# Score and value PSUM banks redistributed, a second rotary buffer, and a later background schedule for the projections

A Trainium2 kernel in raw Bass, reviewed for correctness before it was run.

## The reference

~~~python
import numpy as np
import jax
import jax.numpy as jnp
def _softmax(x, axis=-1):
    return jax.nn.softmax(x, axis=axis)
def _gelu(x):
    return jax.nn.gelu(x, approximate=True)
def _silu(x):
    return jax.nn.silu(x)
def _sigmoid(x):
    return jax.nn.sigmoid(x)
def _layernorm(x, axis=-1, eps=1e-05):
    m = jnp.mean(x, axis=axis, keepdims=True)
    v = jnp.var(x, axis=axis, keepdims=True)
    return (x - m) / jnp.sqrt(v + eps)
def _scatter_add(tgt, idx, src, axis=0):
    return tgt.at[idx].add(src)
def _segment_sum(src, seg, n):
    return jax.ops.segment_sum(src, seg, n)
kernel_name = 'mk_seq_postln_d1_jaxref_r4_859797'
def setup_inputs(seed: int=0):
    np.random.seed(seed)
    _w = jnp.asarray
    def _L0_attn_setup():
        import jax, jax.numpy as jnp
        import numpy as np
        B, T, D = (2, 512, 512)
        HQ, HKV = (32, 8)
        HD = D // HQ
        G = HQ // HKV
        ROPE_BASE = 10000.0
        def _rope(q, k):
            t, d = (q.shape[2], q.shape[3])
            inv_freq = 1.0 / ROPE_BASE ** (jnp.arange(0, d, 2, dtype=jnp.float32) / d)
            ang = jnp.arange(t, dtype=jnp.float32)[:, None] * inv_freq[None, :]
            cos = jnp.concatenate([jnp.cos(ang), jnp.cos(ang)], axis=-1)[None, None]
            sin = jnp.concatenate([jnp.sin(ang), jnp.sin(ang)], axis=-1)[None, None]
            def rot_half(x):
                x1, x2 = jnp.split(x, 2, axis=-1)
                return jnp.concatenate([-x2, x1], axis=-1)
            return (q * cos + rot_half(q) * sin, k * cos + rot_half(k) * sin)
        key = jax.random.key(seed)
        ks = jax.random.split(key, 5)
        s = 0.02
        x = jax.random.normal(ks[0], (B, T, D), dtype=jnp.float32)
        Wq = jax.random.normal(ks[1], (D, D), dtype=jnp.float32) * s
        Wk = jax.random.normal(ks[2], (HKV * HD, D), dtype=jnp.float32) * s
        Wv = jax.random.normal(ks[3], (HKV * HD, D), dtype=jnp.float32) * s
        Wo = jax.random.normal(ks[4], (D, D), dtype=jnp.float32) * s
        return {'x': x, 'Wq': Wq, 'bq': jnp.zeros((D,), jnp.float32), 'Wk': Wk, 'bk': jnp.zeros((HKV * HD,), jnp.float32), 'Wv': Wv, 'bv': jnp.zeros((HKV * HD,), jnp.float32), 'Wo': Wo, 'bo': jnp.zeros((D,), jnp.float32)}
    _L0_attn_in = _L0_attn_setup()
    def _L0_ffn_setup():
        import jax, jax.numpy as jnp
        import numpy as np
        HIDDEN = 512
        INTER = 1408
        B, S = (2, 512)
        def _ternary(key, shape):
            return jax.random.randint(key, shape, -1, 2).astype(jnp.float32)
        key = jax.random.key(seed)
        ks = jax.random.split(key, 7)
        x = jax.random.normal(ks[0], (B, S, HIDDEN), dtype=jnp.float32)
        gate_w = _ternary(ks[1], (INTER, HIDDEN))
        up_w = _ternary(ks[2], (INTER, HIDDEN))
        down_w = _ternary(ks[3], (HIDDEN, INTER))
        gate_s = jax.random.uniform(ks[4], (INTER,), minval=0.01, maxval=0.1, dtype=jnp.float32)
        up_s = jax.random.uniform(ks[5], (INTER,), minval=0.01, maxval=0.1, dtype=jnp.float32)
        down_s = jax.random.uniform(ks[6], (HIDDEN,), minval=0.01, maxval=0.1, dtype=jnp.float32)
        return {'x': x, 'gate_w': gate_w, 'up_w': up_w, 'down_w': down_w, 'gate_s': gate_s, 'up_s': up_s, 'down_s': down_s}
    _L0_ffn_in = _L0_ffn_setup()
    _d = {'L0_attn_x': _L0_attn_in['x'], 'L0_attn_Wq': _L0_attn_in['Wq'], 'L0_attn_bq': _L0_attn_in['bq'], 'L0_attn_Wk': _L0_attn_in['Wk'], 'L0_attn_bk': _L0_attn_in['bk'], 'L0_attn_Wv': _L0_attn_in['Wv'], 'L0_attn_bv': _L0_attn_in['bv'], 'L0_attn_Wo': _L0_attn_in['Wo'], 'L0_attn_bo': _L0_attn_in['bo'], 'L0_ffn_gate_w': _L0_ffn_in['gate_w'], 'L0_ffn_up_w': _L0_ffn_in['up_w'], 'L0_ffn_down_w': _L0_ffn_in['down_w'], 'L0_ffn_gate_s': _L0_ffn_in['gate_s'], 'L0_ffn_up_s': _L0_ffn_in['up_s'], 'L0_ffn_down_s': _L0_ffn_in['down_s']}
    _x0 = _d['L0_attn_x']
    _d['L0_attn_x'] = jax.random.normal(jax.random.fold_in(jax.random.key(seed), 1), (2, 1024, 512), dtype=_x0.dtype)
    del _x0
    return _d
def reference(L0_attn_x, L0_attn_Wq, L0_attn_bq, L0_attn_Wk, L0_attn_bk, L0_attn_Wv, L0_attn_bv, L0_attn_Wo, L0_attn_bo, L0_ffn_gate_w, L0_ffn_up_w, L0_ffn_down_w, L0_ffn_gate_s, L0_ffn_up_s, L0_ffn_down_s):
    def _L0_attn_ref(x, Wq, bq, Wk, bk, Wv, bv, Wo, bo):
        import jax, jax.numpy as jnp
        import numpy as np
        B, T, D = (2, 512, 512)
        HQ, HKV = (32, 8)
        HD = D // HQ
        G = HQ // HKV
        ROPE_BASE = 10000.0
        def _rope(q, k):
            t, d = (q.shape[2], q.shape[3])
            inv_freq = 1.0 / ROPE_BASE ** (jnp.arange(0, d, 2, dtype=jnp.float32) / d)
            ang = jnp.arange(t, dtype=jnp.float32)[:, None] * inv_freq[None, :]
            cos = jnp.concatenate([jnp.cos(ang), jnp.cos(ang)], axis=-1)[None, None]
            sin = jnp.concatenate([jnp.sin(ang), jnp.sin(ang)], axis=-1)[None, None]
            def rot_half(x):
                x1, x2 = jnp.split(x, 2, axis=-1)
                return jnp.concatenate([-x2, x1], axis=-1)
            return (q * cos + rot_half(q) * sin, k * cos + rot_half(k) * sin)
        b, t, _ = x.shape
        Q = (x @ Wq.T + bq).reshape(b, t, HQ, HD).transpose(0, 2, 1, 3)
        K = (x @ Wk.T + bk).reshape(b, t, HKV, HD).transpose(0, 2, 1, 3)
        V = (x @ Wv.T + bv).reshape(b, t, HKV, HD).transpose(0, 2, 1, 3)
        Q, K = _rope(Q, K)
        K = jnp.repeat(K, G, axis=1)
        V = jnp.repeat(V, G, axis=1)
        scores = jnp.einsum('bhqd,bhkd->bhqk', Q, K) / np.sqrt(HD).astype(np.float32)
        w = jax.nn.softmax(scores, axis=-1)
        attn = jnp.einsum('bhqk,bhkd->bhqd', w, V)
        out = attn.transpose(0, 2, 1, 3).reshape(b, t, D)
        return out @ Wo.T + bo
    def _L0_ffn_ref(x, gate_w, up_w, down_w, gate_s, up_s, down_s):
        import jax, jax.numpy as jnp
        import numpy as np
        HIDDEN = 512
        INTER = 1408
        B, S = (2, 512)
        def _ternary(key, shape):
            return jax.random.randint(key, shape, -1, 2).astype(jnp.float32)
        b, s, h = x.shape
        xf = x.reshape(b * s, h)
        g = jnp.einsum('th,ih->ti', xf, gate_w) * gate_s
        u = jnp.einsum('th,ih->ti', xf, up_w) * up_s
        hdn = jax.nn.silu(g) * u
        out = jnp.einsum('ti,hi->th', hdn, down_w) * down_s
        return out.reshape(b, s, -1)
    x = L0_attn_x
    x = _layernorm(x + _L0_attn_ref(x, L0_attn_Wq, L0_attn_bq, L0_attn_Wk, L0_attn_bk, L0_attn_Wv, L0_attn_bv, L0_attn_Wo, L0_attn_bo), axis=-1)
    x = _layernorm(x + _L0_ffn_ref(x, L0_ffn_gate_w, L0_ffn_up_w, L0_ffn_down_w, L0_ffn_gate_s, L0_ffn_up_s, L0_ffn_down_s), axis=-1)
    return x
_drawn_inputs = setup_inputs
def setup_inputs(seed=0):
    import zlib
    import numpy as np
    out = dict(_drawn_inputs(seed))
    spreads = {'L0_attn_bq': (0.0, 0.8),
     'L0_attn_bk': (0.0, 0.8),
     'L0_attn_bv': (0.0, 0.1),
     'L0_attn_bo': (0.0, 0.1)}
    factors = {'L0_attn_Wq': 8.0, 'L0_attn_Wk': 8.0, 'L0_attn_Wv': 6.824}
    for name, (base, spread) in spreads.items():
        noise = np.random.default_rng([zlib.crc32(name.encode()), seed]).standard_normal(out[name].shape)
        drawn = base * np.exp(spread * noise) if base else spread * noise
        out[name] = jnp.asarray(drawn.astype(out[name].dtype))
    for name, factor in factors.items():
        out[name] = (out[name] * factor).astype(out[name].dtype)
    return out
~~~

## The kernel before

This version passed the check below.

~~~python
from contextlib import ExitStack
import numpy as np
import concourse.bass as bass
import concourse.mybir as mybir
F32 = mybir.dt.float32
BF16 = mybir.dt.bfloat16
ALU = mybir.AluOpType
ACT = mybir.ActivationFunctionType
AX = mybir.AxisListType
B, T, D = 2, 1024, 512
NKV, HD, F = 8, 16, 1408
KT = D // 128
FI = F // 128
NG = B * NKV
LEAD = 3
NP_ = 8
QPART = (0, 0, 0, 1, 1, 2)
KPART = (0, 1, 2, 0, 1, 0)
class Count:
    def __init__(self, sem):
        self.sem, self.v = sem, 0
    def add(self, n=1):
        self.v += n
        return (self, self.v)
    def now(self):
        return (self, self.v)
class Queue:
    def __init__(self):
        self.items, self.seen = [], {}
    def wait(self, *points):
        for c, v in points:
            if v > self.seen.get(c, 0):
                self.seen[c] = v
                self.items.append(lambda e, c=c, v=v: e.wait_ge(c.sem, v))
    def do(self, fn, c=None, n=1):
        if c is None:
            self.items.append(fn)
            return None
        self.items.append(lambda e: fn(e).then_inc(c.sem, n))
        return c.add(n)
    def run(self, e):
        for f in self.items:
            f(e)
def post_ln_layer(nc, xT_d, x_d, wqk_d, wv_d, bqk_d, bv_d, wo_d, bo_d, wg_d, wu_d, wd_d, gs_d, us_d, ds_d,
                  cos_d, sin_d, id_d, out_d):
    mscr = nc.dram_tensor("mscr", [2, 96, 128], BF16, kind="Internal").ap()
    pscr = nc.dram_tensor("pscr", [3, 3, 128, 1024], BF16, kind="Internal").ap()
    vscr = nc.dram_tensor("vscr", [8, 256, 1024], F32, kind="Internal").ap()
    rscr = nc.dram_tensor("rscr", [8, 8, 1024], F32, kind="Internal").ap()
    with ExitStack() as ctx:
        def sb(name, shape, dt=F32):
            return ctx.enter_context(nc.sbuf_tensor(name, shape, dt))
        def count(name):
            return Count(ctx.enter_context(nc.semaphore(name)))
        wo = sb("wo", [128, KT, 512])
        x1a = sb("x1a", [128, 8, 512])
        bo = sb("bo", [128, 512])
        ds = sb("ds", [128, 512])
        bv = sb("bv", [128, 128])
        bqk = sb("bqk", [128, 5])
        gs = sb("gs", [128, FI])
        us = sb("us", [128, FI])
        ident = sb("ident", [128, 128])
        identb = sb("identb", [128, 128], BF16)
        half = sb("half", [128, 8])
        st = sb("st", [128, 2, 6])
        mv = sb("mv", [128, 2, 2])
        ve = sb("ve", [128, 2, 2])
        nmx = sb("nmx", [128, 2, 32])
        rmx = sb("rmx", [128, 2, 32])
        mp = sb("mp", [128, 2, 96], BF16)
        mrow = sb("mrow", [96, 2, 128], BF16)
        dn = sb("dn", [128, 64])
        rn = sb("rn", [128, 64])
        A = sb("A", [128, 17152])
        wqk = A[:, 0:2560].rearrange("p (m k c) -> p m k c", m=5, k=KT)
        wv = A[:, 2560:3072].rearrange("p (k c) -> p k c", k=KT)
        xT = A[:, 3072:7168].rearrange("p (h k t) -> p h k t", h=2, k=KT)
        cosT = A[:, 7168:8192]
        sinT = A[:, 8192:9216]
        qraw = [A[:, 9216 + 1024 * i:10240 + 1024 * i] for i in range(2)]
        qrot = A[:, 11264:12288]
        QTp = [A[:, 12288 + 1536 * i:13824 + 1536 * i].bitcast(BF16).rearrange("p (a t) -> p a t", a=3)
               for i in range(2)]
        KTp = A[:, 15360:16896].bitcast(BF16).rearrange("p (a t) -> p a t", a=3)
        wg = A[:, 0:5632].rearrange("p (i k c) -> p i k c", i=FI, k=KT)
        wu = A[:, 5632:11264].rearrange("p (i k c) -> p i k c", i=FI, k=KT)
        wd = A[:, 11264:16896].rearrange("p (i c) -> p i c", i=FI)
        NB_ = 7680 + 512 * NP_ + 2208 + 1024 + 6144 + 1024
        Bn = sb("Bn", [128, NB_])
        o = 0
        Qt, Kt = [], []
        for i in range(3):
            Qt.append(Bn[:, o:o + 2048].bitcast(BF16).rearrange("p (g t) -> p g t", g=4))
            Kt.append(Bn[:, o + 2048:o + 2560].bitcast(BF16))
            o += 2560
        Pb = [Bn[:, o + 512 * i:o + 512 * i + 512] for i in range(NP_)]
        o += 512 * NP_
        Vflat = Bn[:, o:o + 2208]
        Vp = Bn[:, o:o + 2176].rearrange("p (b t v c) -> p b t v c", b=B, t=8, v=NKV)
        vo = o
        o += 2208
        pvs = [Bn[:, o + 512 * i:o + 512 * i + 512] for i in range(2)]
        o += 1024
        AT = [Bn[:, o + 1024 * i:o + 1024 * i + 1024] for i in range(6)]
        o += 6144
        RB = Bn[:, o:o + 1024]
        o += 1024
        assert o == NB_
        x1T = Bn[:, 0:8192].rearrange("p (b k t) -> p b k t", b=4, k=KT)
        fo = 8192
        sg = [Bn[:, fo + 512 * i:fo + 512 * i + 512] for i in range(2)]
        hT = [Bn[:, fo + 1024 + 512 * i:fo + 1536 + 512 * i] for i in range(3)]
        zz = [Bn[:, fo + 2560 + 512 * i:fo + 3072 + 512 * i] for i in range(4)]
        x1b = sb("x1b", [128, 8, 512])
        PSA = ctx.enter_context(nc.psum_tensor("PSA", [128, 4, 512], F32))
        PS2 = ctx.enter_context(nc.psum_tensor("PS2", [128, 2, 512], F32))
        PV = ctx.enter_context(nc.psum_tensor("PV", [128, 2, 512], F32))
        sp, pe, act, dve, pool = (Queue() for _ in range(5))
        def load(dst, src, name, q=sp):
            c = count(name)
            return q.do(lambda e: e.dma_start(dst, src), c, 16)
        r_wqk = [None] * 5
        r_xT = [[None, None], [None, None]]
        r_wqk[4] = load(wqk[:, 4], wqk_d[:, 4], "l_wk")
        r_xT[0][0] = load(xT[:, 0], xT_d[0, 0], "l_xT0")
        r_xT[0][1] = load(xT[:, 1], xT_d[0, 1], "l_xT1")
        r_bqk = load(bqk[:, :], bqk_d, "l_bqk")
        r_cos = load(cosT, cos_d, "l_cos")
        r_sin = load(sinT, sin_d, "l_sin")
        r_wqk[0] = load(wqk[:, 0], wqk_d[:, 0], "l_wq0")
        r_wv = load(wv, wv_d, "l_wv")
        r_bv = load(bv[:, :], bv_d, "l_bv")
        r_id = load(ident[:, :], id_d, "l_id2")
        for m in (1, 2, 3):
            r_wqk[m] = load(wqk[:, m], wqk_d[:, m], f"l_wq{m}")
        r_wo = load(wo[:, :, :], wo_d, "l_wo")
        r_bo = load(bo[:, :], bo_d, "l_bo")
        r_ds = load(ds[:, :], ds_d, "l_ds")
        r_gs = load(gs[:, :], gs_d, "l_gs")
        r_us = load(us[:, :], us_d, "l_us")
        c_x = [count(f"l_x{b}") for b in range(B)]
        r_x = [sp.do(lambda e: e.dma_start(x1a[:, :, :], x_d[0]), c_x[0], 16),
               sp.do(lambda e: e.dma_start(x1b[:, :, :], x_d[1]), c_x[1], 16)]
        x1 = [x1a[:, :, :], x1b[:, :, :]]
        c_cst = count("c_cst")
        dve.do(lambda e: e.memset(Vflat, 1.0), c_cst)
        for i in range(3):
            dve.do(lambda e, i=i: e.memset(Kt[i][96:99, :], 1.0), c_cst)
        r_cst = dve.do(lambda e: e.memset(half[:, :], -0.5), c_cst)
        c_idb = count("c_idb")
        act.wait(r_id)
        r_idb = act.do(lambda e: e.copy(identb[:, :], ident[:, :]), c_idb)
        c_xb = count("c_xb")
        r_xb = []
        def add_bo(b):
            pool.wait(r_x[b], r_bo)
            for t in range(8):
                v = pool.do(lambda e, t=t: e.tensor_tensor(x1[b][:, t, :], x1[b][:, t, :], bo[:, :], ALU.add), c_xb)
            r_xb.append(v)
        c_fill = count("c_fill")
        c_rel = [count("c_rel0"), count("c_rel1")]
        ring = [0]
        def slot():
            s = ring[0] % 2
            ring[0] += 1
            pe.wait(c_rel[s].now())
            return s, PSA[:, 2 * s:2 * s + 2, :]
        c_ev = count("c_ev")
        c_rot = count("c_rot")
        c_rp = count("c_rp")
        c_hm = count("c_hm")
        c_lp = count("c_lp")
        c_rep = [count(f"c_rep{i}") for i in range(3)]
        c_v = count("c_v")
        qn = [0]
        free_raw = [(), ()]
        free_rot = [()]
        free_parts = {0: [], 1: [], "k": []}
        free_scr = [[], [], []]
        c_parts = [count(f"c_parts{i}") for i in range(3)]
        r_parts = {}
        last_xT = {}
        def project(b, m, fast):
            s, ps = slot()
            pe.wait(r_wqk[m])
            for h in range(2):
                pe.wait(r_xT[b][h])
                for k in range(KT):
                    last = h == 1 and k == KT - 1
                    r = pe.do(lambda e, h=h, k=k: e.matmul(ps[:, h, :], wqk[:, m, k, :], xT[:, h, k, :],
                                                           start=(k == 0), stop=(k == KT - 1)),
                              c_fill if last else None)
            last_xT[b] = r
            i = qn[0] % 2
            qn[0] += 1
            raw = qraw[i]
            act.wait(r, r_bqk, *free_raw[i])
            r_ev = act.do(lambda e: e.activation(raw.rearrange("p (a t) -> p a t", a=2), ps, ACT.Identity,
                                                 bias=bqk[:, m:m + 1]), c_rel[s])
            sp.wait(r_ev, *free_rot[0])
            sp.do(lambda e: e.dma_start(qrot[0:64, :], raw[64:128, :]), c_rot, 16)
            r_rot = sp.do(lambda e: e.dma_start(qrot[64:128, :], raw[0:64, :]), c_rot, 16)
            q = dve if fast else pool
            q.wait(r_ev, r_rot, r_cos, r_sin)
            q.do(lambda e: e.tensor_tensor(raw, raw, cosT, ALU.mult), c_rp)
            r = q.do(lambda e: e.tensor_tensor(qrot, qrot, sinT, ALU.mult), c_rp)
            q.wait(r)
            r = q.do(lambda e: e.tensor_tensor(raw, raw, qrot, ALU.add), c_rp)
            key = "k" if m == 4 else m % 2
            dst = KTp if m == 4 else QTp[m % 2]
            yield
            act.wait(r, *free_parts[key])
            free_parts[key] = []
            r = act.do(lambda e: e.copy(dst[:, 0, :], raw), c_hm)
            yield
            dve.wait(r)
            r = dve.do(lambda e: e.tensor_tensor(qrot, raw, dst[:, 0, :], ALU.subtract), c_lp)
            free_raw[i] = (r,)
            yield
            act.wait(r)
            r = act.do(lambda e: e.copy(dst[:, 1, :], qrot), c_hm)
            yield
            dve.wait(r)
            r = dve.do(lambda e: e.tensor_tensor(dst[:, 2, :], qrot, dst[:, 1, :], ALU.subtract), c_lp)
            free_rot[0] = (r,)
            d = 2 if m == 4 else m % 2
            sp.wait(r, *free_scr[d])
            free_scr[d] = []
            r_parts[b, m] = sp.do(lambda e: e.dma_start(pscr[d].rearrange("a p t -> p a t"), dst), c_parts[d], 16)
            free_parts[key] = [r_parts[b, m]]
        def values(b):
            s, ps = slot()
            pe.wait(r_wv)
            for t in range(8):
                pe.wait(r_xT[b][t // 4])
                for k in range(KT):
                    last = t == 7 and k == KT - 1
                    r = pe.do(lambda e, t=t, k=k: e.matmul(
                        ps[:, t // 4, 128 * (t % 4):128 * (t % 4) + 128],
                        xT[:, t // 4, k, 128 * (t % 4):128 * (t % 4) + 128], wv[:, k, :],
                        start=(k == 0), stop=(k == KT - 1)), c_fill if last else None)
            last_xT[b] = r
            dve.wait(r, r_bv, r_cst)
            for h in range(2):
                dve.do(lambda e, h=h: e.tensor_tensor(
                    Vp[:, b, 4 * h:4 * h + 4, :, 0:HD],
                    ps[:, h, :].rearrange("p (t v c) -> p t v c", t=4, v=NKV),
                    bv[:, :].rearrange("p (o v c) -> p o v c", o=1, v=NKV).to_broadcast([128, 4, NKV, HD]),
                    ALU.add), c_v if h == 0 else c_rel[s])
            return c_rel[s].now()
        c_mr = [count(f"c_mr{i}") for i in range(3)]
        r_s2last = {}
        r_rep = {}
        def gather(n):
            b, kv = divmod(n, NKV)
            i = n % 3
            if n >= 3:
                sp.wait(r_s2last[n - 3])
            sp.wait(r_parts[b, 4])
            h0 = 4 * (kv % 2)
            ks = pscr[2].rearrange("a (r h) t -> a r h t", h=8)[:, :, kv, :]
            qs = pscr[(kv // 2) % 2].rearrange("a (r h) t -> a r h t", h=8)[:, :, h0:h0 + 4, :]
            for r0, n_ in ((0, 3), (3, 2), (5, 1)):
                for j in range(r0, r0 + n_):
                    sp.do(lambda e, j=j: e.dma_start(Kt[i][16 * j:16 * j + 16, :], ks[KPART[j]]), c_rep[i], 16)
            sp.wait(r_parts[b, kv // 2])
            for j in range(6):
                v = sp.do(lambda e, j=j: e.dma_start(Qt[i][16 * j:16 * j + 16, :, :], qs[QPART[j]]), c_rep[i], 16)
            r_rep[n] = v
            free_scr[2].append(v)
            free_scr[(kv // 2) % 2].append(v)
        c_mx = count("c_mx")
        c_ms = count("c_ms")
        c_mrow = count("c_mrow")
        c_md = [count(f"c_md{i}") for i in range(2)]
        r_mx = {}
        r_mp = {}
        r_mr = {}
        r_mread = [(), ()]
        def maxima(n, g, qt):
            i = n % 3
            s, ps = slot()
            pe.wait(r_rep[n])
            for h in range(2):
                r = pe.do(lambda e, h=h: e.matmul(ps[:, h, :], Qt[i][0:96, g, 128 * qt:128 * qt + 128],
                                                  Kt[i][0:96, 512 * h:512 * h + 512], start=True, stop=True),
                          c_fill if h == 1 else None)
                if h == 0:
                    yield
            dve.wait(r)
            if (g, qt) == (0, 0) and n >= 2:
                dve.wait(r_mp[n - 2])
            r_mx[n] = dve.do(lambda e: e.tensor_reduce(nmx[:, n % 2, 8 * g + qt:8 * g + qt + 1], ps, AX.XY,
                                                       ALU.max, negate=True), c_rel[s])
            r_mxs[n, s] = r_mx[n]
        r_mxs = {}
        def split_max(n):
            a, r_, m = nmx[:, n % 2, :], rmx[:, n % 2, :], mp[:, n % 2, :].rearrange("p (g a t) -> p g a t", g=4, a=3)
            av, rv = a.rearrange("p (g t) -> p g t", g=4), r_.rearrange("p (g t) -> p g t", g=4)
            dve.wait(r_mxs[n, 0], r_mxs[n, 1])
            if n >= 2:
                dve.wait(r_trd[n - 2])
            for k in range(2):
                src = av if k == 0 else rv
                r = dve.do(lambda e, k=k, src=src: e.tensor_copy(m[:, :, k, :], src), c_ms)
                dve.wait(r)
                dst = rv if k == 0 else m[:, :, 2, :]
                r = dve.do(lambda e, k=k, src=src, dst=dst: e.tensor_tensor(dst, src, m[:, :, k, :], ALU.subtract),
                           c_ms)
                dve.wait(r)
            r_mp[n] = r
        r_trd = {}
        def turn_max(n):
            s, ps = slot()
            pe.wait(r_mp[n], r_idb)
            pb = ps[0:96, 0, 0:64].bitcast(BF16)
            r = pe.do(lambda e: e.transpose(pb, mp[:, n % 2, :], identb[:, :]), c_fill)
            r_trd[n] = r
            dve.wait(r)
            if n >= 2:
                dve.wait(r_mw[n - 2])
            r = dve.do(lambda e: e.tensor_copy(mrow[:, n % 2, :], pb), c_rel[s])
            sp.wait(r)
            if n >= 2:
                sp.wait(r_mr[n - 2])
            r = sp.do(lambda e: e.dma_start(mscr[n % 2], mrow[:, n % 2, :]), c_md[n % 2], 16)
            r_mw[n] = r
            sp.wait(r)
            i = n % 3
            r_mr[n] = sp.do(lambda e: e.dma_start(
                Qt[i][96:99, :, :], mscr[n % 2].rearrange("(g a t) c -> a g (t c)", g=4, a=3)), c_mr[i], 16)
        r_mw = {}
        c_s2 = count("c_s2")
        c_exp = count("c_exp")
        c_pv = count("c_pv")
        c_pve = count("c_pve")
        s2n = [0]
        r_exp = {}
        r_pv = {}
        r_vp = {}
        r_pve = {}
        c_num = [count(f"c_num{i}") for i in range(2)]
        c_dr = count("c_dr")
        c_rc = count("c_rc")
        c_rw = count("c_rw")
        c_rb = count("c_rb")
        c_at = count("c_at")
        r_at = {}
        r_num = {}
        r_pj = {}
        r_den = {}
        def scores(n, qh, kt, g):
            i = n % 3
            c = s2n[0]
            s2n[0] += 1
            if c >= 2:
                pe.wait(r_exp[c - 2])
            pe.wait(r_mr[n], r_rep[n])
            r = pe.do(lambda e: e.matmul(PS2[:, c % 2, :], Kt[i][0:99, 128 * kt:128 * kt + 128],
                                         Qt[i][0:99, g, 512 * qh:512 * qh + 512], start=True, stop=True), c_s2)
            r_s2last[n] = r
            act.wait(r)
            if c >= NP_:
                act.wait(r_pv[(c - NP_) // 4])
            r_exp[c] = act.do(lambda e: e.activation(Pb[c % NP_], PS2[:, c % 2, :], ACT.Exp, scale=0.25), c_exp)
        def weigh(u):
            n, w = divmod(u, 16)
            qh, kt = divmod(w, 8)
            b, kv = divmod(n, NKV)
            bank = (2 * n + qh) % 2
            if kt == 0:
                pe.wait(r_vp[b])
                if 2 * n + qh >= 2:
                    pe.wait(r_pve[2 * n + qh - 2])
            for g in range(4):
                c = 4 * u + g
                pe.wait(r_exp[c])
                r = pe.do(lambda e, g=g, c=c: e.matmul(
                    PV[32 * g:32 * g + 32, bank, :],
                    Bn[:, vo + ((b * 8 + kt) * NKV + kv) * 17:vo + ((b * 8 + kt) * NKV + kv) * 17 + 32],
                    Pb[c % NP_], start=(kt == 0), stop=(kt == 7), tile_position=(0, 32 * g)),
                    c_pv if g == 3 else None)
            r_pv[u] = r
            if kt == 7:
                finish(n, qh, r)
        def finish(n, qh, r):
            b, kv = divmod(n, NKV)
            h = 2 * n + qh
            kc = b * 4 + kv // 2
            at = AT[kc % 6]
            act.wait(r)
            if h >= 2:
                act.wait(*r_num[h - 2])
            r_pve[h] = act.do(lambda e: e.copy(pvs[h % 2], PV[:, h % 2, :]), c_pve)
            sp.wait(r_pve[h])
            rows = slice(128 * (kv % 2), 128 * (kv % 2) + 128)
            v = sp.do(lambda e: e.dma_start(vscr[kc, rows, 512 * qh:512 * qh + 512], pvs[h % 2]), c_num[h % 2], 16)
            r_num[h] = (v,)
            if kv % 2 == 1 and qh == 1:
                sp.wait(*r_num[h - 1], *r_num[h])
                if kc >= 1:
                    sp.wait(r_recip[kc - 1])
                src = vscr[kc].rearrange("(h r) t -> h r t", r=32)
                r = sp.do(lambda e: e.dma_start(dn[:, :], src[:, 16, :].rearrange("h (a c) -> h a c", c=64)), c_dr, 16)
                dve_later.append((kc, r))
                if kc >= 6:
                    sp.wait(r_pj[0])
                r_nr[kc] = sp.do(lambda e: e.dma_start(at, src[:, 0:16, :]), c_nr[kc % 2], 16)
        c_nr = [count(f"c_nr{i}") for i in range(2)]
        r_nr = {}
        r_recip = {}
        r_rw = {}
        dve_later = []
        def reciprocals():
            while dve_later:
                kc, r = dve_later.pop(0)
                dve.wait(r)
                if kc >= 1:
                    dve.wait(r_rw[kc - 1])
                r_recip[kc] = dve.do(lambda e: e.reciprocal(rn[:, :], dn[:, :]), c_rc)
                sp.wait(r_recip[kc])
                r = sp.do(lambda e: e.dma_start(rscr[kc].rearrange("h (a c) -> (h a) c", c=64), rn[:, :]), c_rw, 16)
                r_rw[kc] = r
                sp.wait(r)
                if kc >= 1:
                    sp.wait(r_at[kc - 1])
                r = sp.do(lambda e: e.dma_start(
                    RB, rscr[kc].rearrange("(h o) t -> h o t", o=1).to_broadcast([8, 16, 1024])), c_rb, 16)
                at = AT[kc % 6]
                pool.wait(r, r_nr[kc])
                r_at[kc] = pool.do(lambda e: e.tensor_tensor(at, at, RB, ALU.mult), c_at)
        c_y = count("c_y")
        c_st = count("c_st")
        c_ve = count("c_ve")
        c_x1 = count("c_x1")
        r_x1 = {}
        def normalise(dst, src, r_src, done, then):
            dve.wait(*r_src, *last_ln)
            for j in range(2):
                r = dve.do(lambda e, j=j: e.bn_stats(st[:, j, :], src[j]), c_st)
            dve.wait(r)
            for j in range(2):
                r = dve.do(lambda e, j=j: e.bn_aggr(mv[:, j, :], st[:, j, :]), c_st)
            pool.wait(r, r_cst)
            r = pool.do(lambda e: e.tensor_scalar(ve[:, 0, :], mv[:, :, 1], 1e-5, None, ALU.add), c_ve)
            pool.wait(r)
            r = pool.do(lambda e: e.tensor_tensor(ve[:, 1, :], ve[:, 0, :], half[:, 0:2], ALU.pow), c_ve)
            yield
            dve.wait(r)
            for j in range(2):
                r = dve.do(lambda e, j=j: e.tensor_scalar(dst[j], src[j], mv[:, j, 0:1], ve[:, 1, j:j + 1],
                                                          ALU.subtract, ALU.mult), done)
            last_ln[:] = [r]
            then(r)
        last_ln = []
        def out_project(b, t2):
            s, ps = slot()
            pe.wait(r_wo)
            for j in range(2):
                t = 2 * t2 + j
                for k in range(KT):
                    kc = 4 * b + k
                    pe.wait(r_at[kc])
                    r = pe.do(lambda e, j=j, k=k, t=t, kc=kc: e.matmul(
                        ps[:, j, :], AT[kc % 6][:, 128 * t:128 * t + 128], wo[:, k, :],
                        start=(k == 0), stop=(k == KT - 1)), c_fill if (j, k) == (1, KT - 1) else None)
            r_pj[b] = r
            y = x1[b][:, 2 * t2:2 * t2 + 2, :]
            dve.wait(r, r_xb[b])
            r = dve.do(lambda e: e.tensor_tensor(y, y, ps, ALU.add), c_rel[s])
            rows = [x1[b][:, 2 * t2 + j, :] for j in range(2)]
            yield from normalise(rows, rows, [r], c_x1, lambda r: r_x1.__setitem__((b, t2), r))
        def whole(*gens):
            for g in gens:
                for _ in g:
                    pass
        def spread(gen, n, w, step):
            def go():
                try:
                    next(gen)
                except StopIteration:
                    return
                at = cur[0] + step
                background.setdefault(divmod(at, 16), []).append(go)
            background.setdefault((n, w), []).append(go)
        cur = [0]
        whole(project(0, 4, True), project(0, 0, True))
        r_vp[0] = values(0)
        gather(0)
        gather(1)
        background = {}
        def put(n, w, f):
            background.setdefault((n, w), []).append(f)
        stream = []
        for n in range(NG):
            stream += [(n, g, qt) for g in range(4) for qt in range(8)]
        def steps():
            for n, g, qt in stream:
                yield from maxima(n, g, qt)
                if (g, qt) == (3, 7):
                    split_max(n)
                    turns.append(n)
                elif (g, qt) == (0, 1) and turns:
                    turn_max(turns.pop(0))
                yield
        halves = steps()
        def advance(k):
            for _ in range(k):
                next(halves, None)
        turns = []
        for k in range(32):
            advance(2)
            if k == 12:
                whole(project(0, 1, True))
        advance(4)
        advance(4 * LEAD - 4)
        add_bo(0)
        add_bo(1)
        for m in (2, 3):
            spread(project(0, m, False), 2 * m - 3, 4, 2)
        def load_b1():
            sp.wait(last_xT[0])
            for h in range(2):
                r_xT[1][h] = load(xT[:, h], xT_d[1, h], f"l_xTb{h}")
        put(4, 0, load_b1)
        spread(project(1, 4, False), 5, 4, 2)
        spread(project(1, 0, False), 5, 14, 2)
        put(6, 14, lambda: r_vp.__setitem__(1, values(1)))
        for m in (1, 2, 3):
            spread(project(1, m, False), 2 * m + 5, 4, 2)
        r_w = {}
        def load_ffn():
            sp.wait(last_xT[1], r_parts[1, 3], r_rep[NG - 1])
            for i in range(FI):
                for nm, dst, src in (("g", wg, wg_d), ("u", wu, wu_d), ("d", wd, wd_d)):
                    r_w[nm, i] = load(dst[:, i], src[:, i], f"l_w{nm}{i}")
        for t2 in range(4):
            spread(out_project(0, t2), 9, 1 + 4 * t2, 2)
        for n in range(NG):
            if n + 2 < NG:
                put(n, 3 if n != 6 else 10, lambda n=n: gather(n + 2))
        put(14, 2, load_ffn)
        U = 16 * NG
        for u in range(U + 1):
            if u < U:
                n, w = divmod(u, 16)
                qh, kt = divmod(w, 8)
                for g in range(4):
                    scores(n, qh, kt, g)
                    advance(1)
            if u >= 1:
                weigh(u - 1)
            if u < U:
                cur[0] = u
                if w == 3 or u == U - 1:
                    reciprocals()
                for f in background.get((n, w), []):
                    f()
                if n == NG - 2 and w == 15 - LEAD:
                    turn_max(turns.pop(0))
        reciprocals()
        c_xt = count("c_xt")
        r_xt = {}
        free_b = [r_exp[4 * U - 1], r_pv[U - 1]]
        def turn_x1(tb, pair):
            b = tb // 2
            t2 = 2 * (tb % 2) + pair
            s, ps = slot()
            pe.wait(r_x1[b, t2], r_id)
            for j in range(2):
                for k in range(KT):
                    r = pe.do(lambda e, j=j, k=k: e.transpose(ps[:, j, 128 * k:128 * k + 128],
                                                              x1[b][:, 2 * t2 + j, 128 * k:128 * k + 128],
                                                              ident[:, :]), c_fill if (j, k) == (1, KT - 1) else None)
            act.wait(r, *free_b)
            for j in range(2):
                c0 = 256 * pair + 128 * j
                r = act.do(lambda e, j=j, c0=c0: e.copy(x1T[:, tb, :, c0:c0 + 128],
                                                        ps[:, j, :].rearrange("p (k c) -> p k c", k=KT)),
                           c_xt if j == 0 else c_rel[s])
            r_xt[tb] = r_xt.get(tb, []) + [r]
        c_sg = count("c_sg")
        c_dn = count("c_dn")
        c_z = count("c_z")
        c_o = count("c_o")
        c_out = [count(f"c_out{i}") for i in range(4)]
        r_h = {}
        r_sgf = {}
        r_dn = {}
        r_zf = {}
        r_zd = [(), ()]
        def gate_up(tb, i):
            s, ps = slot()
            pe.wait(r_w["g", i], r_w["u", i], *r_xt[tb])
            for j, w in ((0, wg), (1, wu)):
                for k in range(KT):
                    r = pe.do(lambda e, j=j, w=w, k=k: e.matmul(ps[:, j, :], w[:, i, k, :], x1T[:, tb, k, :],
                                                                start=(k == 0), stop=(k == KT - 1)),
                              c_fill if (j, k) == (1, KT - 1) else None)
            q = tb * FI + i
            act.wait(r, r_gs, *free_b)
            if q >= 2:
                act.wait(r_h[q - 2])
            r = act.do(lambda e: e.activation(sg[q % 2], ps[:, 0, :], ACT.Silu, scale=gs[:, i:i + 1]), c_sg)
            dve.wait(r, r_us)
            if q >= 3:
                dve.wait(r_dn[q - 3])
            r_h[q] = dve.do(lambda e: e.scalar_tensor_tensor(out=hT[q % 3], in0=ps[:, 1, :], scalar=us[:, i:i + 1],
                                                             in1=sg[q % 2], op0=ALU.mult, op1=ALU.mult), c_rel[s])
        def bank(t):
            return PS2[:, t, :] if t < 2 else PV[:, t - 2, :]
        def down(tb, i):
            q = tb * FI + i
            pe.wait(r_h[q], r_w["d", i])
            if i == 0:
                pe.wait(*(free_b + [r_pve[2 * NG - 1], r_pve[2 * NG - 2]] if tb == 0 else r_zf[tb - 1]))
            for t in range(4):
                r = pe.do(lambda e, t=t: e.matmul(bank(t), hT[q % 3][:, 128 * t:128 * t + 128], wd[:, i, :],
                                                  start=(i == 0), stop=(i == FI - 1)), c_dn if t == 3 else None)
            r_dn[q] = r
        def second_norm(tb):
            b = tb // 2
            r_zf[tb] = []
            dve.wait(r_dn[tb * FI + FI - 1], r_ds)
            for t in range(4):
                dve.wait(*r_zd[t // 2])
                r = dve.do(lambda e, t=t: e.tensor_tensor(zz[t], bank(t), ds[:, :], ALU.mult), c_z)
                r_zf[tb].append(r)
            for p in range(2):
                for j in range(2):
                    t = 2 * p + j
                    xt = x1[b][:, 4 * (tb % 2) + t, :]
                    dve.wait(r_zf[tb][t])
                    r = dve.do(lambda e, t=t, xt=xt: e.tensor_tensor(zz[t], zz[t], xt, ALU.add), c_z)
                rows = [zz[2 * p], zz[2 * p + 1]]
                got = []
                whole(normalise(rows, rows, [r], c_o, got.append))
                sp.wait(got[0])
                t0 = 512 * tb + 256 * p
                for j in range(2):
                    v = sp.do(lambda e, j=j, t0=t0, p=p: e.dma_start(
                        out_d[t0 + 128 * j:t0 + 128 * j + 128, :], zz[2 * p + j]), c_out[p], 16)
                r_zd[p] = (v,)
        for pair in range(2):
            turn_x1(0, pair)
        seq = [(tb, i) for tb in range(4) for i in range(FI)]
        for k, (tb, i) in enumerate(seq):
            gate_up(tb, i)
            if tb == 0 and i in (3, 5, 7, 9):
                whole(out_project(1, (i - 3) // 2))
            if i in (4, 6) and tb < 3:
                turn_x1(tb + 1, 0 if i == 4 else 1)
            if k >= 1:
                down(*seq[k - 1])
                if seq[k - 1][1] == FI - 1:
                    second_norm(seq[k - 1][0])
        down(*seq[-1])
        second_norm(3)
        sp.wait(c_out[0].now(), c_out[1].now(), c_num[0].now(), c_num[1].now(), c_rw.now(), c_md[0].now(), c_md[1].now())
        block = ctx.enter_context(nc.Block())
        @block.sync
        def _(e):
            sp.run(e)
        @block.tensor
        def _(e):
            pe.run(e)
        @block.scalar
        def _(e):
            act.run(e)
        @block.vector
        def _(e):
            dve.run(e)
        @block.gpsimd
        def _(e):
            pool.run(e)
def kernel(**inputs):
    import concourse.bacc as bacc
    from concourse.bass_utils import run_bass_kernel_spmd
    g = {k: np.asarray(v) for k, v in inputs.items()}
    x = g["L0_attn_x"]
    perm = np.array([16 * h + 8 * a + d for a in range(2) for d in range(8) for h in range(8)])
    wqk = np.concatenate([g["L0_attn_Wq"].reshape(4, 128, D)[:, perm], g["L0_attn_Wk"][perm][None]])
    bqk = np.concatenate([g["L0_attn_bq"].reshape(4, 128)[:, perm], g["L0_attn_bk"][perm][None]])
    rows = lambda v, n=128: np.ascontiguousarray(np.broadcast_to(v[None, :], (n, v.shape[0])))
    inv = (np.float32(1) / np.power(np.float32(10000), np.arange(0, 16, 2, dtype=np.float32) / np.float32(16)))
    ang = (inv.astype(np.float32)[:, None] * np.arange(T, dtype=np.float32)[None]).astype(np.float64)
    cos, sin = np.cos(ang).astype(np.float32), np.sin(ang).astype(np.float32)
    cosT = np.concatenate([np.repeat(cos, 8, 0)] * 2)
    sinT = np.concatenate([np.repeat(-sin, 8, 0), np.repeat(sin, 8, 0)])
    arrays = {
        "xT": x.transpose(0, 2, 1).reshape(B, KT, 128, 2, 512).transpose(0, 3, 2, 1, 4),
        "x": x.reshape(B, 8, 128, D).transpose(0, 2, 1, 3),
        "wqk": wqk.reshape(5, 128, KT, 128).transpose(3, 0, 2, 1),
        "wv": g["L0_attn_Wv"].reshape(128, KT, 128).transpose(2, 1, 0),
        "bqk": bqk.T,
        "bv": rows(g["L0_attn_bv"]),
        "wo": g["L0_attn_Wo"].T.reshape(KT, 128, D).transpose(1, 0, 2),
        "bo": rows(g["L0_attn_bo"]),
        "wg": g["L0_ffn_gate_w"].reshape(FI, 128, KT, 128).transpose(3, 0, 2, 1),
        "wu": g["L0_ffn_up_w"].reshape(FI, 128, KT, 128).transpose(3, 0, 2, 1),
        "wd": g["L0_ffn_down_w"].reshape(D, FI, 128).transpose(2, 1, 0),
        "gs": g["L0_ffn_gate_s"].reshape(FI, 128).T,
        "us": g["L0_ffn_up_s"].reshape(FI, 128).T,
        "ds": rows(g["L0_ffn_down_s"]),
        "cosT": cosT,
        "sinT": sinT,
        "ident": np.eye(128, dtype=np.float32),
    }
    arrays = {f"in_{k}": np.ascontiguousarray(v) for k, v in arrays.items()}
    nc = bacc.Bacc("TRN2", target_bir_lowering=False, num_devices=1)
    args = [nc.dram_tensor(k, v.shape, mybir.dt.from_np(v.dtype), kind="ExternalInput").ap()
            for k, v in arrays.items()]
    out = nc.dram_tensor("out_dram", (B * T, D), F32, kind="ExternalOutput").ap()
    post_ln_layer(nc, *args, out)
    r = run_bass_kernel_spmd(nc, [arrays], core_ids=[0])
    return r.results[0]["out_dram"].reshape(B, T, D)
~~~

## The change

The change gives the score matmuls three PSUM banks instead of two, so TensorE can run further ahead of the exponentials, and pays for it by keeping the weighted-value accumulator in one bank. The rotary scratch `qrot` becomes a pair indexed like `qraw`, each with its own DMA semaphore and release point. `spread` takes a list of steps, so a background projection leaves five units between issuing its rotary work and consuming it, and ScalarE and VectorE do not stall on the GpSimd multiplies.

~~~diff
--- before.py
+++ after.py
@@ -78,9 +78,9 @@
         xT = A[:, 3072:7168].rearrange("p (h k t) -> p h k t", h=2, k=KT)
         cosT = A[:, 7168:8192]
         sinT = A[:, 8192:9216]
         qraw = [A[:, 9216 + 1024 * i:10240 + 1024 * i] for i in range(2)]
-        qrot = A[:, 11264:12288]
+        qrots = [A[:, 11264:12288], sb("qrot1", [128, 1024])[:, :]]
         QTp = [A[:, 12288 + 1536 * i:13824 + 1536 * i].bitcast(BF16).rearrange("p (a t) -> p a t", a=3)
                for i in range(2)]
         KTp = A[:, 15360:16896].bitcast(BF16).rearrange("p (a t) -> p a t", a=3)
         wg = A[:, 0:5632].rearrange("p (i k c) -> p i k c", i=FI, k=KT)
@@ -113,10 +113,10 @@
         hT = [Bn[:, fo + 1024 + 512 * i:fo + 1536 + 512 * i] for i in range(3)]
         zz = [Bn[:, fo + 2560 + 512 * i:fo + 3072 + 512 * i] for i in range(4)]
         x1b = sb("x1b", [128, 8, 512])
         PSA = ctx.enter_context(nc.psum_tensor("PSA", [128, 4, 512], F32))
-        PS2 = ctx.enter_context(nc.psum_tensor("PS2", [128, 2, 512], F32))
-        PV = ctx.enter_context(nc.psum_tensor("PV", [128, 2, 512], F32))
+        PS2 = ctx.enter_context(nc.psum_tensor("PS2", [128, 3, 512], F32))
+        PV = ctx.enter_context(nc.psum_tensor("PV", [128, 512], F32))
         sp, pe, act, dve, pool = (Queue() for _ in range(5))
         def load(dst, src, name, q=sp):
             c = count(name)
             return q.do(lambda e: e.dma_start(dst, src), c, 16)
@@ -166,17 +166,17 @@
             ring[0] += 1
             pe.wait(c_rel[s].now())
             return s, PSA[:, 2 * s:2 * s + 2, :]
         c_ev = count("c_ev")
-        c_rot = count("c_rot")
+        c_rot = [count(f"c_rot{i}") for i in range(2)]
         c_rp = count("c_rp")
         c_hm = count("c_hm")
         c_lp = count("c_lp")
         c_rep = [count(f"c_rep{i}") for i in range(3)]
         c_v = count("c_v")
         qn = [0]
         free_raw = [(), ()]
-        free_rot = [()]
+        free_rot = [(), ()]
         free_parts = {0: [], 1: [], "k": []}
         free_scr = [[], [], []]
         c_parts = [count(f"c_parts{i}") for i in range(3)]
         r_parts = {}
@@ -193,15 +193,15 @@
                               c_fill if last else None)
             last_xT[b] = r
             i = qn[0] % 2
             qn[0] += 1
-            raw = qraw[i]
+            raw, qrot = qraw[i], qrots[i]
             act.wait(r, r_bqk, *free_raw[i])
             r_ev = act.do(lambda e: e.activation(raw.rearrange("p (a t) -> p a t", a=2), ps, ACT.Identity,
                                                  bias=bqk[:, m:m + 1]), c_rel[s])
-            sp.wait(r_ev, *free_rot[0])
-            sp.do(lambda e: e.dma_start(qrot[0:64, :], raw[64:128, :]), c_rot, 16)
-            r_rot = sp.do(lambda e: e.dma_start(qrot[64:128, :], raw[0:64, :]), c_rot, 16)
+            sp.wait(r_ev, *free_rot[i])
+            sp.do(lambda e: e.dma_start(qrot[0:64, :], raw[64:128, :]), c_rot[i], 16)
+            r_rot = sp.do(lambda e: e.dma_start(qrot[64:128, :], raw[0:64, :]), c_rot[i], 16)
             q = dve if fast else pool
             q.wait(r_ev, r_rot, r_cos, r_sin)
             q.do(lambda e: e.tensor_tensor(raw, raw, cosT, ALU.mult), c_rp)
             r = q.do(lambda e: e.tensor_tensor(qrot, qrot, sinT, ALU.mult), c_rp)
@@ -222,9 +222,9 @@
             r = act.do(lambda e: e.copy(dst[:, 1, :], qrot), c_hm)
             yield
             dve.wait(r)
             r = dve.do(lambda e: e.tensor_tensor(dst[:, 2, :], qrot, dst[:, 1, :], ALU.subtract), c_lp)
-            free_rot[0] = (r,)
+            free_rot[i] = (r,)
             d = 2 if m == 4 else m % 2
             sp.wait(r, *free_scr[d])
             free_scr[d] = []
             r_parts[b, m] = sp.do(lambda e: e.dma_start(pscr[d].rearrange("a p t -> p a t"), dst), c_parts[d], 16)
@@ -353,32 +353,31 @@
         def scores(n, qh, kt, g):
             i = n % 3
             c = s2n[0]
             s2n[0] += 1
-            if c >= 2:
-                pe.wait(r_exp[c - 2])
+            if c >= 3:
+                pe.wait(r_exp[c - 3])
             pe.wait(r_mr[n], r_rep[n])
-            r = pe.do(lambda e: e.matmul(PS2[:, c % 2, :], Kt[i][0:99, 128 * kt:128 * kt + 128],
+            r = pe.do(lambda e: e.matmul(PS2[:, c % 3, :], Kt[i][0:99, 128 * kt:128 * kt + 128],
                                          Qt[i][0:99, g, 512 * qh:512 * qh + 512], start=True, stop=True), c_s2)
             r_s2last[n] = r
             act.wait(r)
             if c >= NP_:
                 act.wait(r_pv[(c - NP_) // 4])
-            r_exp[c] = act.do(lambda e: e.activation(Pb[c % NP_], PS2[:, c % 2, :], ACT.Exp, scale=0.25), c_exp)
+            r_exp[c] = act.do(lambda e: e.activation(Pb[c % NP_], PS2[:, c % 3, :], ACT.Exp, scale=0.25), c_exp)
         def weigh(u):
             n, w = divmod(u, 16)
             qh, kt = divmod(w, 8)
             b, kv = divmod(n, NKV)
-            bank = (2 * n + qh) % 2
             if kt == 0:
                 pe.wait(r_vp[b])
-                if 2 * n + qh >= 2:
-                    pe.wait(r_pve[2 * n + qh - 2])
+                if u >= 8:
+                    pe.wait(r_pve[2 * n + qh - 1])
             for g in range(4):
                 c = 4 * u + g
                 pe.wait(r_exp[c])
                 r = pe.do(lambda e, g=g, c=c: e.matmul(
-                    PV[32 * g:32 * g + 32, bank, :],
+                    PV[32 * g:32 * g + 32, :],
                     Bn[:, vo + ((b * 8 + kt) * NKV + kv) * 17:vo + ((b * 8 + kt) * NKV + kv) * 17 + 32],
                     Pb[c % NP_], start=(kt == 0), stop=(kt == 7), tile_position=(0, 32 * g)),
                     c_pv if g == 3 else None)
             r_pv[u] = r
@@ -391,9 +390,9 @@
             at = AT[kc % 6]
             act.wait(r)
             if h >= 2:
                 act.wait(*r_num[h - 2])
-            r_pve[h] = act.do(lambda e: e.copy(pvs[h % 2], PV[:, h % 2, :]), c_pve)
+            r_pve[h] = act.do(lambda e: e.copy(pvs[h % 2], PV[:, :]), c_pve)
             sp.wait(r_pve[h])
             rows = slice(128 * (kv % 2), 128 * (kv % 2) + 128)
             v = sp.do(lambda e: e.dma_start(vscr[kc, rows, 512 * qh:512 * qh + 512], pvs[h % 2]), c_num[h % 2], 16)
             r_num[h] = (v,)
@@ -474,15 +473,16 @@
         def whole(*gens):
             for g in gens:
                 for _ in g:
                     pass
-        def spread(gen, n, w, step):
+        def spread(gen, n, w, steps_):
+            steps_ = iter(steps_)
             def go():
                 try:
                     next(gen)
                 except StopIteration:
                     return
-                at = cur[0] + step
+                at = cur[0] + next(steps_, 2)
                 background.setdefault(divmod(at, 16), []).append(go)
             background.setdefault((n, w), []).append(go)
         cur = [0]
         whole(project(0, 4, True), project(0, 0, True))
@@ -517,27 +517,27 @@
         advance(4 * LEAD - 4)
         add_bo(0)
         add_bo(1)
         for m in (2, 3):
-            spread(project(0, m, False), 2 * m - 3, 4, 2)
+            spread(project(0, m, False), 2 * m - 3, 4, (5,))
         def load_b1():
             sp.wait(last_xT[0])
             for h in range(2):
                 r_xT[1][h] = load(xT[:, h], xT_d[1, h], f"l_xTb{h}")
         put(4, 0, load_b1)
-        spread(project(1, 4, False), 5, 4, 2)
-        spread(project(1, 0, False), 5, 14, 2)
+        spread(project(1, 4, False), 5, 4, (5,))
+        spread(project(1, 0, False), 5, 14, (5,))
         put(6, 14, lambda: r_vp.__setitem__(1, values(1)))
         for m in (1, 2, 3):
-            spread(project(1, m, False), 2 * m + 5, 4, 2)
+            spread(project(1, m, False), 2 * m + 5, 4, (5,))
         r_w = {}
         def load_ffn():
             sp.wait(last_xT[1], r_parts[1, 3], r_rep[NG - 1])
             for i in range(FI):
                 for nm, dst, src in (("g", wg, wg_d), ("u", wu, wu_d), ("d", wd, wd_d)):
                     r_w[nm, i] = load(dst[:, i], src[:, i], f"l_w{nm}{i}")
         for t2 in range(4):
-            spread(out_project(0, t2), 9, 1 + 4 * t2, 2)
+            spread(out_project(0, t2), 9, 1 + 4 * t2, (2,))
         for n in range(NG):
             if n + 2 < NG:
                 put(n, 3 if n != 6 else 10, lambda n=n: gather(n + 2))
         put(14, 2, load_ffn)
@@ -608,9 +608,9 @@
                 dve.wait(r_dn[q - 3])
             r_h[q] = dve.do(lambda e: e.scalar_tensor_tensor(out=hT[q % 3], in0=ps[:, 1, :], scalar=us[:, i:i + 1],
                                                              in1=sg[q % 2], op0=ALU.mult, op1=ALU.mult), c_rel[s])
         def bank(t):
-            return PS2[:, t, :] if t < 2 else PV[:, t - 2, :]
+            return PS2[:, t, :] if t < 3 else PV[:, :]
         def down(tb, i):
             q = tb * FI + i
             pe.wait(r_h[q], r_w["d", i])
             if i == 0:
~~~

## The check

The check is the build for the chip, then a run in the instruction-level simulator with its race detector on. The run must end, and the outputs must be finite and agree with the reference within bounds. The ways it can end:

A. it passes
B. a data race: two accesses to the same memory (SBUF, PSUM or DRAM) that nothing orders, a PSUM bank conflict among them
C. a semaphore race: a wait that different increments can meet, or an increment or clear that is not ordered with a wait and can change what the wait sees
D. deadlock or hang: instructions wait on each other for ever, whether the build finds the cycle, the simulator stops, or the run times out
E. NaN or inf turns up in an output or on the way
F. wrong values: finite, but they differ from the reference by more than the check allows
G. a read of memory that was never written or still holds another tile's data, or an access out of bounds
H. the build refuses the kernel: no space, an operand or instruction that the hardware rules do not allow, or a check of the builder such as low-precision accumulation
I. the chip stops the program with an error

## The review, before the run

**PSUM space.** PSA takes 4 banks, PS2 `[128, 3, 512]` takes 3 and PV `[128, 512]` takes 1. That is exactly 8, and every 512-column slice fills one bank.

**PS2 reuse.** Score `c` writes bank `c % 3` after `pe.wait(r_exp[c - 3])`, and the Exp reads the same `c % 3`. Modulus and lag agree. The first three trips need no wait. `Pb` still rotates over 8 and is still guarded by `r_pv[(c - NP_) // 4]`.

**PV, one bank.** With h = 2n + qh, `weigh` at kt == 0 and u >= 8 waits for `r_pve[2 * n + qh - 1]`, the ScalarE copy of the previous half. `finish` runs inside `weigh(u)` at kt == 7, so that key exists before the next kt == 0 is emitted. The copy itself waits for `r`, the last matmul of its half. TensorE and ScalarE therefore alternate on the bank. Each quadrant holds one accumulation group at a time.

**FFN use of the banks.** `bank(t)` gives PS2 for t < 3 and PV for t = 3. `down` at tb 0 waits for the last Exp, the last `r_pv` and both last `r_pve`. Later blocks wait for all four `r_zf[tb - 1]`.

**qrot pair.** Projections alternate: (0,4) 0, (0,0) 1, (0,1) 0, (0,2) 1, (0,3) 0, (1,4) 1, (1,0) 0, (1,1) 1, (1,2) 0, (1,3) 1. The rotation DMAs wait for `free_rot[i]`, the last VectorE read of that buffer. That read itself follows the ScalarE copy of `qrot`. `i`, `raw` and `qrot` are generator locals, so the lambdas keep the right buffer.

**Semaphores.** `c_rot[i]` receives two increments of 16 per use, and the consumer waits for the sum. The next pair is issued only after `free_rot[i]`, which follows that wait. `c_rp` is raised by VectorE in fast projections and by GpSimd later. The old shared `free_rot` ordered (0,1) before (0,2). The order still holds: ScalarE waits for (0,1)'s `c_rp` before the `activation` giving (0,2)'s `r_ev`, for which GpSimd waits.

**Stretched schedule, the least trusted place.** Segments now fall at +0, +5, +7, +9 and +11 units.
- (1,4) runs from (5,4) to (5,15), while (1,0) starts at (5,14), so they now overlap. They use different `qraw`, `qrots` and `c_rot`, and different destinations (`KTp` and `QTp[0]`).
- (1,0) ends at u = 94 + 11 = 105, which is (6,9). `gather(8)` is emitted at (6,10), one unit later, so `r_parts[1, 0]` exists.
- (0,2), (0,3), (1,1), (1,2) and (1,3) end at w = 15 of n = 1, 3, 7, 9 and 11. Gathers 4, 6, 10, 12 and 14 come at w = 3 of n = 2, 4, 8, 10 and 12.
- `pscr[2]` is rewritten at (5,15), after `gather(7)` at (5,3) has added its release to `free_scr[2]`. The other `pscr` rewrites also come after their readers.
- `load_ffn` at (14,2) comes after (11,15). Its wait for `r_parts[1, 3]` and earlier SP waits cover all reused parts of A.

**PSA ring.** Only first segments take slots, and they stay at the same units. Advances are even at each background point, so no `maxima` is half open when another slot is taken.

**Deadlock.** Every wait names a point already emitted and each queue keeps emission order, so the graph has no cycle.

**SBUF.** Per partition: A 68608, Bn 88704, x1a and x1b 32768, the rest about 15.7 KB, plus 4096 for `qrot1`. The total is about 209.9 KB. The Trainium skill's SBUF page gives about 208 KiB (212992 bytes) usable, so it fits with about 3 KB left.

**Numerics.** No operand, dtype or summation order changes, and no new memory is read before its first write.

Chances: A 91%, B 3%, C 1.5%, D 1%, E 0.3%, F 0.7%, G 0.5%, H 1.7%, I 0.3%.

Forecast: A

## The result

The version passed the check.

## Which parts matter

Each of these was run through the same check:

- the change without its part at lines 226 to 366 (from `free_rot[0] = (r,)`) of the kernel before: passed the check

## Why

The riskiest place is the overlap of two projections. With steps of 5, 2, 2, 2 units, `spread(project(1, 4, False), 5, 4, (5,))` runs its segments at (5,4), (5,9), (5,11), (5,13) and (5,15). The first segment of (1,0) is emitted at (5,14). At that moment (1,4) has not yet emitted its last subtract, which reads `qrot`, and no release point for it exists yet.

What keeps the two apart is the buffer choice, `raw, qrot = qraw[i], qrots[i]`. Projection (1,4) is the sixth, so it has index 1, and (1,0) has index 0. Had the longer steps come with a single `qrot`, the rotation DMAs of (1,0) could have overwritten data that (1,4) still had to read, with no wait to stop them. That variant was not run.

The release `free_rot[i] = (r,)` is a different matter. The run with that line and the `scores` edits left out passed. There `free_rot[1]` stays empty, so buffer 1 has no explicit release. SP nevertheless waits for the same subtract in `sp.wait(r, *free_scr[d])`, before it stores the parts. The users of buffer 1 are (0,0), (0,2), (1,4), (1,1) and (1,3), and each emits that wait before the next begins. SP's own queue order therefore covers the reuse. In the full change too, `Queue.wait` skips the `free_rot[i]` point, because SP has by then already waited for that `c_lp` value.

That run also kept two score banks in the three-bank PS2, with lag 2. So the third bank is not needed for correctness. In the full change `PS2[:, c % 3, :]` and `r_exp[c - 3]` agree. Keeping `c % 2` with lag 3 would have let score c overwrite a bank whose Exp c - 2 nothing had waited for; not run.

PV now has one bank, so the writer must wait for the copy of the half just before it: `pe.wait(r_pve[2 * n + qh - 1])`. The guard `u >= 8` is the first unit of half 1, and `finish` for half 0 is emitted in `weigh(7)`, before it. The old lag of two halves would have removed this direct order. An indirect one might remain. Before `weigh(8)`, the score matmul c = 39 waits for `r_exp[36]`, and that Exp stands after the half-0 copy on ScalarE's queue. Whether that chain would satisfy the check is not run.

The stretched schedule must still store parts before a gather names them. (1,0) ends at (6,9) and `gather(8)` is emitted at (6,10), a margin of one unit. With a first step of 6 the last segment would be appended to the (6,10) list behind the gather. The gather would then look up `r_parts[1, 0]` before it exists and stop the Python program; not run.

The build accepted the third PS2 bank (4 + 3 + 1 = 8) and the added 4096 bytes per partition.

The evidence does not settle which of the remaining waits could be dropped, since only one part was left out. No run shows whether the change is faster.

## On a chip

The pass says nothing about the speed gained on a chip, and no timing is shown. It also leaves open the real accuracy of the exponentials: the Trainium skill's page "ScalarE: Activation LUTs" reports a measured error of up to 165 ULP for `exp`, and nothing shown says whether the simulator models it.

## The review in hindsight

The forecast was right. The deciding step was to lay the new segment offsets out in units and find both consequences: (1,4) and (1,0) overlap at (5,14) on different `qraw`, `qrots` and `c_rot`, and (1,0) ends at (6,9), one unit before `gather(8)`. The bank arithmetic for PS2 and the single PV also held.

One point is incomplete. The review rests the reuse of `qrot` on `free_rot[i]` alone. The run without that line passed, and the code shows why: `sp.wait(r, *free_scr[d])` already makes SP wait for the same VectorE subtract before any later rotation DMA into that buffer. Since `Queue.wait` skips a point its queue has already waited for, the wait named emits no instruction here; the one in force is that earlier wait for the same point.

## What to carry to other kernels

When background work is stretched over more steps, write out the start and end of every piece and look for pairs that newly overlap; where the second piece starts before the first has emitted its release point for a buffer, the pair needs separate buffers or a schedule that emits the release first, because in a builder like this one a release point that has not been emitted yet cannot be waited for. When a rotation of banks changes depth, check that the index modulus and the wait's lag change together, and that a buffer cut to one copy is waited on at lag one. An explicit release may be redundant where the same queue already waits for the same reader, as the run with a part left out showed here.
